# A change to a kernel

A Trainium2 kernel in raw Bass. Each change is traced through the code before it is run; then its result is given, and at the end why.

## The inputs

From the reference program:

~~~python
kernel_name = 'mk_macaron_d2_jaxref_r8_7d0402'
~~~

The reference program's inputs, by name, type and shape:

~~~text
L0_attn_x: float32 [8, 256, 128]
L0_attn_ln_scale: float32 [128]
L0_attn_ln_bias: float32 [128]
L0_attn_W_hidden: float32 [128, 512]
L0_attn_b_hidden: float32 [512]
L0_attn_W_qk: float32 [128, 128]
L0_attn_b_qk: float32 [128]
L0_attn_os_weight: float32 [2, 128]
L0_attn_os_bias: float32 [2, 128]
L0_attn_W_out: float32 [256, 128]
L0_attn_b_out: float32 [128]
L0_ffn_norm_scale: float32 [128]
L0_ffn_w_router: float32 [8, 128]
L0_ffn_w_up: float32 [8, 512, 128]
L0_ffn_w_down: float32 [8, 128, 256]
L1_attn_wq: float32 [128, 64]
L1_attn_bq: float32 [64]
L1_attn_wk: float32 [128, 64]
L1_attn_bk: float32 [64]
L1_attn_wv: float32 [128, 128]
L1_attn_bv: float32 [128]
L1_attn_wo: float32 [128, 128]
L1_attn_bo: float32 [128]
L1_ffn_norm_scale: float32 [128]
L1_ffn_w_router: float32 [8, 128]
L1_ffn_w_up: float32 [8, 704, 128]
L1_ffn_w_down: float32 [8, 128, 352]
~~~

## The kernel

This version passes the check below. Parts that the changes do not touch are left out, as marked.

~~~python
import concourse.bass as bass
from concourse import mybir
from contextlib import ExitStack
F32 = mybir.dt.float32
F32R = mybir.dt.float32r
BF16 = mybir.dt.bfloat16
I32 = mybir.dt.int32
ALU = mybir.AluOpType
ACT = mybir.ActivationFunctionType
AX = mybir.AxisListType
P = 128
NT = 512
TB = NT // P
NB = 4
E = 8
SEQ = 256
HID = 256
HIDDEN = (256, 352)
CHUNKS = (2, 3)
PAD = 32
RING = 6
AHEAD = 4
HEADS, F, G = 16, 4, 8
LAYER = (0, 0, 1, 1)
BIAS = 2 * HID + 2 * P
HUGE = 3.0e38
GROUPS = [[0], [1], [2], [3]]
STEP = [[0, 1, 2, 3], [0, 1, 2, 3], [0, 1, 2, 3], [0, 1, 2, 3]]
NG = len(GROUPS)
GROUP_OF = [[g for b in range(NB) for g in STEP[s] if b in GROUPS[g]] for s in range(4)]
TILES = [(2 * NT * len(g) + E * (P - 1)) // P for g in GROUPS]
CH = [TB * len(g) for g in GROUPS]
PARTS = [(s, g) for s in range(4) for g in STEP[s]]
START = [{}, {}, {}, {}]
SLOTS = 0
for s_, g_ in PARTS:
    START[s_][g_] = SLOTS
    SLOTS += TILES[g_]
LAYER1 = START[2][STEP[2][0]]
PHASE = [(s, g) for s, g in PARTS for _ in range(TILES[g])]
ROUNDS = [(s, g, a, min(4, TILES[g] - a)) for s, g in PARTS for a in range(0, TILES[g], 4)]
END_ROUND = [START[s][g] + a + n for s, g, a, n in ROUNDS]
ROUND_OF = [r for r, (s, g, a, n) in enumerate(ROUNDS) for _ in range(n)]
GATHER = 3
STORE = 3
DOWN = 2
ROWS_AT = 2
LOAD_ROWS = 3
LEAD = 38
LAG = (3, 25, 9, 15, 2)
COMBINE = (((8, 10),),
# ... lines 52 to 54 left out
ATTENTION = (({3: 11, 4: 11, 5: 12, 6: 12, 7: 14, 8: 15, 9: 16, 10: 17, 11: 18, 12: 19, 13: 19, 14: 20, 15: 21},),
             None,
             ({3: 13, 4: 14, 5: 15, 6: 16, 7: 17, 8: 18, 9: 18, 10: 18, 11: 19, 12: 19, 13: 22, 14: 22, 15: 23, 16: 24, 17: 26, 18: 27, 19: 27, 20: 29, 21: 30},),
             None)
ROUTE = (({"stats": 3, "guess": 3, "root": 8, "norm": 8, "skip": 15, "z": 9, "score": 12, "first": 12, "second": 15, "rank": 17, "assign": 17, "weights": 25, "scatter": 23},
          {"stats": 8, "guess": 10, "root": 11, "norm": 16, "skip": 17, "z": 20, "score": 23, "first": 23, "second": 23, "rank": 24, "assign": 24, "weights": 27, "scatter": 30},
# ... lines 61 to 64 left out
WAY = ((1, 2, 0, 0), (0, 0, 0, 0), (0, 0, 0, 0), (0, 0, 0, 0), (0, 0, 0, 0))
SPAN = 60
FIRST_SLOT = -30
END_SLOT = SLOTS + 14
ROUND_AT = [START[s][g] + a - ROWS_AT for s, g, a, n in ROUNDS]
LOAD_AT = [t - LOAD_ROWS for t in ROUND_AT]
def end_of(s, b):
    g = GROUP_OF[max(s, 0)][b]
    late = LAG[s + 1] * GROUPS[g].index(b)
    return (START[0][g] - LEAD if s < 0 else START[s][g] + TILES[g]) + late
def chains(t):
    return [(s, b, t - end_of(s, b)) for s in range(-1, 4) for b in range(NB) if 0 <= t - end_of(s, b) < SPAN]
def t_stages(s, b, o):
    return [j for j, at in ATTENTION[s][WAY[s + 1][b]].items() if at == o]
def route_at(s1, b):
    return ROUTE[s1][WAY[s1][b]]
def combine_at(s, b):
    return COMBINE[s][WAY[s + 1][b]]
# ... lines 83 to 92 left out
UP_TURN = []
for n_, (s_, g_) in enumerate(PHASE):
    UP_TURN += [(n_, "both")] if LAYER[s_] == 0 else [(n_, "gate"), (n_, "up")]
UP_BANK = {turn: q for q, turn in enumerate(UP_TURN)}
LATE = 8
LAST = PARTS[-1]
LATE_AT = START[LAST[0]][LAST[1]] + LATE
LATE_TILES = TILES[LAST[1]] - LATE
LATE_T, LATE_STORE, LATE_LOAD = (LATE_AT - LATE + at for at in (-8, -7, -6))
LATE_MATRIX = [LATE_AT - LATE + at for at in (1, 2, 8, 11, 12, 13, 14)]
LATE_SUM = {SLOTS - 1: (0, 1), SLOTS: (2, 3), SLOTS + DOWN: tuple(range(4, LATE_TILES))}
class Links:
    def __init__(self, eng, sem):
        self.eng, self.sem, self.n = eng, sem, 0
    def __call__(self, ins):
        self.n += 1
        ins.then_inc(self.sem, 1)
        self.eng.wait_ge(self.sem, self.n)
def after(eng, sem, count):
    if count > 0:
        eng.wait_ge(sem, count)
def macaron(nc, x, up0, down0, up1, down1a, down1b, router, norm, att0_w, att0_qk, att0_out, att0_cols,
            att1_w, att1_out, bias_rows, out):
    ctx = ExitStack()
    with ctx:
        def sb(name, cols, dt=F32, rows=P):
            return ctx.enter_context(nc.sbuf_tensor(name, [rows, cols], dt))
        def sem(name):
            return ctx.enter_context(nc.semaphore(name))
        def bank(name):
            return ctx.enter_context(nc.psum_tensor(name, [P, NT], F32))
# ... lines 124 to 128 left out
        X = sb("x_res", NB * NT)
        Z = sb("rms_out", NB * NT)
# ... lines 131 to 136 left out
        R = [region[:, i * NT:(i + 1) * NT] for i in range(8)]
# ... lines 138 to 173 left out
        wsum = sb("w_sum", TB)
        w1 = [sb(f"w_first{b}", TB) for b in range(NB)]
        w2 = [sb(f"w_second{b}", TB) for b in range(NB)]
        pick = [sb(f"picked{g}", CH[g] * 2 * E) for g in range(NG)]
        chosen = [sb(f"chosen{g}", (CH[g] + 1) * E, BF16) for g in range(NG)]
        JT = max(CH)
        over_tile = sb("over_tile", E * JT)
        n_tiles = sb("n_tiles", E)
        end_tile = sb("end_tile", E)
        base = sb("base", E)
        row_of = sb("row_of", max(CH) * E)
        row_pick = sb("row_pick", max(CH) * 2 * E)
        pos_f = sb("rows_of_f", 2 * max(CH))
        rows_1 = sb("rows_from_one", 2 * TB)
        pos = [sb(f"rows_of{g}", CH[g] * 2, I32) for g in range(NG)]
        is_end = sb("is_end", max(TILES) * E)
        eid_f = sb("expert_f", max(TILES))
        eid = [sb(f"expert{g}", TILES[g], I32) for g in range(NG)]
        ident = sb("ident", P)
        ones = sb("ones", P)
# ... lines 194 to 200 left out
        prio = sb("priority", TB * E)
        tile_no = sb("tile_no", max(TILES) * E)
        tile_rows = sb("tile_rows", E * JT)
        zeros = sb("zeros", NT)
        brows = sb("bias_rows", BIAS, BF16, rows=3)
        bias_v, bias_o0, bias_qkv, bias_o1 = (brows[:, a:z] for a, z in ((0, HID), (HID, HID + P), (HID + P, 2 * HID + P), (2 * HID + P, BIAS)))
        wr = sb("router", 2 * E)
        wn = sb("norm", 2)
        w_hid = sb("a0_hidden", 2 * HID)
        w_qk = sb("a0_qk", P)
        w_o0 = sb("a0_out", 2 * P)
        cols0 = sb("a0_cols", 9)
        w_qkv = sb("a1_qkv", 2 * P)
        w_o1 = sb("a1_out", P)
        U = [bank(f"up_gate{i}") for i in range(3)]
        Y = [bank(f"y{i}") for i in range(2)]
        S = [bank(f"side{i}") for i in range(3)]
        xg_d = [nc.dram_tensor(f"rows_dram{g}", [TILES[g] * P, P], F32, kind="Internal").ap() for g in range(NG)]
        y_d = [nc.dram_tensor(f"y_dram{g}", [TILES[g] * P, P], F32, kind="Internal").ap() for g in range(NG)]
        early_d = nc.dram_tensor("y_early", [(LATE + 1) * P, P], F32, kind="Internal").ap()
        late_d = nc.dram_tensor("late_rows_dram", [4 * TB, P], F32, kind="Internal").ap()
        x_loaded = [sem(f"x_loaded{b}") for b in range(NB)]
        norm_loaded = sem("norm_loaded")
        small_loaded = sem("small_loaded")
        up_loaded = [sem(f"up_loaded{i}") for i in range(RING)]
        bias_loaded = sem("bias_loaded")
        down_loaded = sem("down_loaded")
        down1_loaded = sem("down1_loaded")
        zero_stored = [sem(f"zero_stored{g}") for g in range(NG)]
        scattered = [sem(f"scattered{g}") for g in range(NG)]
        rows_loaded = [sem(f"rows_loaded{i}") for i in range(4)]
        y_stored = [sem(f"y_stored{i}") for i in range(4)]
        gathered = [[sem(f"gathered{b}_{h}") for h in range(2)] for b in range(NB)]
        out_stored = sem("out_stored")
        late_stored, late_loaded, early_zero = sem("late_stored"), sem("late_loaded"), sem("early_zero")
        late_ready, late_T, late_copied, late_matrix, late_sum = sem("late_ready"), sem("late_T"), sem("late_copied"), sem("late_matrix"), sem("late_sum")
        zeros_ready = sem("zeros_ready")
        consts, const_base, const_pe = sem("consts"), sem("const_base"), sem("const_pe")
        bias_split = sem("bias_split")
        rows_T, rows_ready, s2_free = sem("rows_T"), sem("rows_ready"), sem("s2_free")
        gate_done, up_done = sem("gate_done"), sem("up_done")
        silu_done, mult_done = sem("silu_done"), sem("mult_done")
        down_done, y_done = sem("down_done"), sem("y_done")
        x_done, combined = [sem(f"x_done{s}") for s in range(4)], sem("combined")
        ln1_var, ln1_rstd = sem("ln1_var"), sem("ln1_rstd")
        yn_ready, ynT_ready, xT_ready = sem("yn_ready"), sem("ynT_ready"), sem("xT_ready")
        proj_ready, proj_used = sem("proj_ready"), sem("proj_used")
        qk_ready, sim_ready, relu_ready, sq_ready = sem("qk_ready"), sem("sim_ready"), sem("relu_ready"), sem("sq_ready")
        av_ready, og_ready, ao_ready = sem("av_ready"), sem("og_ready"), sem("ao_ready")
        qkv_ready, min_ready, v_ready, exp_ready = sem("qkv_ready"), sem("min_ready"), sem("v_ready"), sem("exp_ready")
        phi_ready, kv_ready, hi_ready, lo_ready, kcum_ready, den_used = sem("phi_ready"), sem("kv_ready"), sem("hi_ready"), sem("lo_ready"), sem("kcum_ready"), sem("den_used")
        cum_ready, cum_used = sem("cum_ready"), sem("cum_used")
        att_ready, attT_ready, attT_used = sem("att_ready"), sem("attT_ready"), sem("attT_used")
        b_var, b_rstd, z_ready, skip_done = sem("b_var"), sem("b_rstd"), sem("z_ready"), sem("skip_done")
        onehot_ready = sem("onehot_ready")
        zT_ready, score_ready, d_ready, th_ready = sem("zT_ready"), sem("score_ready"), sem("d_ready"), sem("th_ready")
        chosen_ready, rank_ready, pos_ready, eid_ready = sem("chosen_ready"), sem("rank_ready"), sem("pos_ready"), sem("eid_ready")
        skip_ready, dve_link = sem("skip_ready"), sem("dve_link")
        def xs(t, b, at=0, n=NT):
            return t[:, b * NT + at:b * NT + at + n]
        def tiles(ap, cols=P):
            return ap.rearrange("p (t c) -> p t c", c=cols)
        def over(ap, n):
            return ap.unsqueeze(2).to_broadcast([ap.shape[0], ap.shape[1], n])
        def last_of(s, b):
            return b == GROUPS[GROUP_OF[s][b]][-1]
        def gidx(s, g):
            return PARTS.index((s, g)) + 1
        def turns(s, g):
            return sum(g in STEP[i] for i in range(s + 1))
        block = ctx.enter_context(nc.Block())
        @block.sync
        def _(sp):
            def load_x(b):
                sp.dma_start(tiles(xs(X, b)), x[b * NT:(b + 1) * NT, :].rearrange("(t p) d -> p t d", p=P)).then_inc(x_loaded[b], 16)
            def store_zeros(g):
                view = xg_d[g].rearrange("(p t) d -> p t d", p=P)
                for a in range(0, TILES[g], 4):
                    n = min(4, TILES[g] - a)
                    sp.dma_start(view[:, a:a + n, :], tiles(zeros[:, 0:n * P])).then_inc(zero_stored[g], 16)
            load_x(0)
            sp.dma_start(wn[:, :], norm).then_inc(norm_loaded, 16)
            sp.dma_start(wr[:, :], router).then_inc(norm_loaded, 16)
            sp.wait_ge(zeros_ready, 1)
            store_zeros(0)
            load_x(1)
            sp.dma_start(dn0[:, :], down0).then_inc(down_loaded, 16)
            load_x(2)
            load_x(3)
            sp.dma_start(stage[:, :], bias_rows).then_inc(bias_loaded, 16)
            for dst, src in ((w_hid, att0_w), (w_qk, att0_qk), (w_o0, att0_out), (cols0, att0_cols), (w_qkv, att1_w), (w_o1, att1_out)):
                sp.dma_start(dst[:, :], src).then_inc(small_loaded, 16)
            store_zeros(1)
            def load_rows(r):
                if r == 0:
                    return
                s, g, a, n = ROUNDS[r]
                sp.wait_ge(scattered[g], 16 * 2 * CH[g] * turns(s, g))
                if r >= 4:
                    sp.wait_ge(s2_free, S2_TURN["rows", r - 4])
                sp.dma_start(tiles(xg[r % 4][:, 0:n * P]), xg_d[g][a * P:(a + n) * P, :].rearrange("(t p) d -> p t d", p=P)).then_inc(rows_loaded[r % 4], 16)
            def load_up(n):
                s, g = PHASE[n]
                l = LAYER[s]
                w = 2 * HIDDEN[l]
                a = n - START[s][g]
                if a == 0:
                    sp.wait_ge(eid_ready, gidx(s, g))
                if n >= RING:
                    sp.wait_ge(gate_done, n - RING + 1)
                    after(sp, up_done, n - RING + 1 - LAYER1)
                v = sp.value_load(eid[g][0:1, a:a + 1], min_val=0, max_val=E - 1)
                sp.dma_start(upW[n % RING][:, 0:w], (up0, up1)[l][:, bass.ds(v * w, w)]).then_inc(up_loaded[n % RING], 16)
            def slot(t):
                if 0 <= t + AHEAD < SLOTS:
                    load_up(t + AHEAD)
                for r in range(len(ROUNDS)):
                    s, g, a, n = ROUNDS[r]
                    if (s, g) == LAST and a >= LATE:
                        continue
                    if END_ROUND[r] + (STORE if (s, g) != LAST else 1) - 1 == t:
                        y_to = early_d if (s, g) == LAST else y_d[g]
                        sp.wait_ge(y_done, r + 1)
                        sp.dma_start(y_to[a * P:(a + n) * P, :].rearrange("(t p) d -> p t d", p=P), tiles(ysb[r % 4][:, 0:n * P])).then_inc(y_stored[r % 4], 16)
                for r in range(len(ROUNDS)):
                    if LOAD_AT[r] == t:
                        load_rows(r)
                for g in range(2, NG):
                    if t == 10 * g - 18:
                        store_zeros(g)
                if t == LATE_STORE:
                    sp.wait_ge(late_copied, 1)
                    sp.dma_start(late_d, late_rows[:, :]).then_inc(late_stored, 16)
                if t == LATE_LOAD:
                    sp.wait_ge(late_stored, 16)
                    sp.dma_start(late_all[:, :], late_d.rearrange("a p -> (a p)").unsqueeze(0).to_broadcast([P, 4 * NT])).then_inc(late_loaded, 16)
                if t == 32:
                    sp.dma_start(dn1a[:, :], down1a).then_inc(down1_loaded, 16)
                    sp.dma_start(dn1b[:, :], down1b).then_inc(down1_loaded, 16)
                    sp.dma_start(early_d[LATE * P:, :], zeros[:, 0:P]).then_inc(early_zero, 16)
                for s, b, o in chains(t):
                    if s == 3 and o == combine_at(s, b)[1]:
                        sp.wait_ge(x_done[s], b + 1)
                        sp.dma_start(out[b * NT:(b + 1) * NT, :].rearrange("(t p) d -> p t d", p=P), tiles(xs(X, b))).then_inc(out_stored, 16)
            for t in range(FIRST_SLOT, END_SLOT):
                slot(t)
            sp.wait_ge(out_stored, 16 * NB)
        @block.gpsimd
        def _(pool):
# ... lines 350 to 359 left out
            pool.memset(ones_b[:, :], 1.0)
            pool.memset(mhalf[:, :], -0.5)
            for e in range(E):
                pool.memset(tiles(prio[:, :], E)[:, :, e:e + 1], float(E - e))
            for j in range(max(TILES)):
                pool.memset(tile_no[:, j * E:(j + 1) * E], float(j))
            for j in range(JT):
                pool.memset(tiles(tile_rows[:, :], JT)[:, :, j:j + 1], float(j * P))
            for g in range(NG):
                last = pool.memset(chosen[g][:, CH[g] * E:(CH[g] + 1) * E], 0.0)
            last.then_inc(consts, 1)
            pool.wait_ge(const_base, 5)
            pool.affine_select(out=ident[:, :], in_=ident[:, :], compare_op=ALU.not_equal, fill=1.0, base=0,
                               pattern=[[-1, P]], channel_multiplier=1).then_inc(consts, 1)
            pool.affine_select(out=row1[:, :], in_=row1[:, :], compare_op=ALU.is_gt, fill=0.0, base=0,
                               pattern=[[0, 1]], channel_multiplier=1).then_inc(consts, 1)
            pool.affine_select(out=row2[:, :], in_=row2[:, :], compare_op=ALU.is_gt, fill=0.0, base=-1,
                               pattern=[[0, 1]], channel_multiplier=1).then_inc(consts, 1)
            pool.affine_select(out=tri[:, :], in_=tri[:, :], compare_op=ALU.is_ge, fill=0.0, base=0,
                               pattern=[[1, P]], channel_multiplier=-1).then_inc(consts, 1)
            pool.affine_select(out=before_me[:, :], in_=before_me[:, :], compare_op=ALU.is_gt, fill=0.0, base=0,
                               pattern=[[1, P]], channel_multiplier=-1).then_inc(consts, 1)
            pool.wait_ge(consts, 7)
            pool.tensor_copy(before_b[:, :], before_me[:, :]).then_inc(const_pe, 1)
            def pace(t):
                if 1 < t <= SLOTS:
                    pool.wait_ge(silu_done, t - 1)
            def route(s1, b, o, t):
                k = NB * s1 + b + 1
                g = GROUP_OF[s1][b]
                if o == route_at(s1, b)["root"]:
                    pool.wait_ge(b_var, k)
                    pool.tensor_tensor(b_rs[:, :], b_ve[:, :], mhalf[:, :], ALU.pow).then_inc(b_rstd, 1)
                c = o - route_at(s1, b)["scatter"]
                if last_of(s1, b) and 0 <= c < CH[g]:
                    if c == 0:
                        pool.wait_ge(pos_ready, gidx(s1, g))
                        if turns(s1, g) == 1:
                            pool.wait_ge(zero_stored[g], 16 * ((TILES[g] + 3) // 4))
                    pace(t)
                    for at in (2 * c, 2 * c + 1):
                        pool.indirect_dma_start(out=xg_d[g], out_offset=bass.IndirectOffsetOnAxis(ap=pos[g][:, at:at + 1], axis=0),
                                                in_=xs(Z, GROUPS[g][c // TB], c % TB * P, P), in_offset=None,
                                                bounds_check=TILES[g] * P - 1, oob_is_err=False).then_inc(scattered[g], 16)
            def gather(s, b, o, t):
                g = GROUP_OF[s][b]
                c = o - GATHER
                if (s, g) == LAST:
                    return
                if 0 <= c < TB:
                    if c == 0:
                        for r in range(len(ROUNDS)):
                            if ROUNDS[r][0:2] == (s, g):
                                pool.wait_ge(y_stored[r % 4], 16 * (r // 4 + 1))
                        after(pool, combined, NB * s + b - 1)
                    pace(t)
                    i = TB * GROUPS[g].index(b) + c
                    for k2 in range(2):
                        at = 2 * i + k2
                        pool.indirect_dma_start(out=gath[b % 2][:, (TB * k2 + c) * P:(TB * k2 + c + 1) * P], out_offset=None,
                                                in_=y_d[g], in_offset=bass.IndirectOffsetOnAxis(ap=pos[g][:, at:at + 1], axis=0),
                                                bounds_check=TILES[g] * P - 1, oob_is_err=False).then_inc(gathered[b][c // 2], 16)
            def gather_early(c):
                s, g = LAST
                b = GROUPS[g][0]
                if c == 0:
                    for r in range(len(ROUNDS)):
                        if ROUNDS[r][0:2] == LAST and ROUNDS[r][2] < LATE:
                            pool.wait_ge(y_stored[r % 4], 16 * (r // 4 + 1))
                    pool.wait_ge(early_zero, 16)
                    pool.wait_ge(late_ready, 1)
                    pool.wait_ge(combined, NB * s + b - 1)
                for k2 in range(2):
                    at = 2 * c + k2
                    pool.indirect_dma_start(out=gath[b % 2][:, (TB * k2 + c) * P:(TB * k2 + c + 1) * P], out_offset=None,
                                            in_=early_d, in_offset=bass.IndirectOffsetOnAxis(ap=early_pos[:, at:at + 1], axis=0),
                                            bounds_check=(LATE + 1) * P - 1, oob_is_err=False).then_inc(gathered[b][c // 2], 16)
            def attention(l, j, ka):
                if j == 5:
                    pool.wait_ge(ln1_var, ka + 4 * l)
                    pool.tensor_tensor(a_rs[:, :], a_ve[:, :], mhalf[:, 0:TB], ALU.pow).then_inc(ln1_rstd, 1)
                if l == 1 and j in (13, 14, 15, 16):
                    t = j - 13
                    if t == 0:
                        pool.wait_ge(phi_ready, ka)
                    if t % 2 == 0:
                        pool.wait_ge(v_ready, 2 * ka - 1 + t // 2)
                    kk = R[0][:, t * P + 64:(t + 1) * P].rearrange("p (h f) -> p h f", f=F)
                    vv = R[1][:, t * P:(t + 1) * P].rearrange("p (h g) -> p h g", g=G)
                    pool.tensor_tensor(R[3 + t].rearrange("p (h f g) -> p h f g", f=F, g=G),
                                       kk.unsqueeze(3).to_broadcast([P, HEADS, F, G]),
                                       vv.unsqueeze(2).to_broadcast([P, HEADS, F, G]), ALU.mult).then_inc(kv_ready, 1)
            def slot(t):
                for s, b, o in chains(t):
                    if s in (0, 2):
                        for j in t_stages(s, b, o):
                            attention(s // 2, j, b + 1)
                    if s < 3:
                        route(s + 1, b, o, t)
                    if s >= 0:
                        gather(s, b, o, t)
                if 0 <= t - LATE_AT - GATHER < TB:
                    gather_early(t - LATE_AT - GATHER)
# ... lines 463 to 465 left out
        def _(act):
            def store_y(r):
                n = ROUNDS[r][3]
                act.wait_ge(down_done, r + 1)
                if r >= 4:
                    act.wait_ge(y_stored[r % 4], 16 * (r // 4))
                act.activation(ysb[r % 4][:, 0:n * P], Y[r % 2][:, 0:n * P], ACT.Copy).then_inc(y_done, 1)
            def silu(n):
                l = LAYER[PHASE[n][0]]
                w = CHUNKS[l] * P
                act.wait_ge(gate_done, n + 1)
                src = U[UP_BANK[n, "both" if l == 0 else "gate"] % 3][:, 0:w]
                act.activation(hid[n % 4][:, 0:w], src, ACT.Silu).then_inc(silu_done, 1)
            def rows(r):
                s, g, a, n = ROUNDS[r]
                act.wait_ge(rows_T, r + 1)
                act.activation(xgT[r % 3][:, 0:n * P], S[2][:, 0:n * P], ACT.Copy, scale=wn[:, LAYER[s]:LAYER[s] + 1]).then_inc(s2_free, 1)
            def route(s1, b, o):
                l = LAYER[s1]
                k = NB * s1 + b + 1
                if o == route_at(s1, b)["z"]:
                    act.wait_ge(zT_ready, k)
                    act.activation(zT[:, :], S[2][:, :], ACT.Copy, scale=wn[:, l:l + 1]).then_inc(s2_free, 1)
                if o == route_at(s1, b)["skip"] + 1:
                    act.wait_ge(z_ready, k)
                    act.wait_ge(skip_ready, k)
                    for c in range(TB):
                        last = act.activation(xs(X, b, c * P, P), xs(X, b, c * P, P), ACT.Identity, scale=b_mul[:, c:c + 1], bias=b_add[:, c:c + 1])
                    last.then_inc(skip_done, 1)
                if o == route_at(s1, b)["rank"]:
                    act.wait_ge(d_ready, k)
                    if l == 0:
                        act.activation(th[:, 0:TB], lg[:, 0:TB], ACT.Tanh, scale=0.5).then_inc(th_ready, 1)
                    else:
                        act.activation(th[:, :], lg[:, :], ACT.Tanh, scale=0.5).then_inc(th_ready, 1)
            def attention(l, j, ka):
                if j == 7:
                    act.wait_ge(ynT_ready, ka + 4 * l)
                    if l == 0:
                        act.activation(xT[:, :], S[1][:, :], ACT.Identity, scale=cols0[:, 0:1], bias=cols0[:, 1:2]).then_inc(xT_ready, 1)
                    else:
                        act.activation(xT[:, :], S[1][:, :], ACT.Copy).then_inc(xT_ready, 1)
                if l == 0:
                    for i in {8: (0, 1), 9: (2, 3), 10: (4,)}.get(j, ()):
                        act.wait_ge(proj_ready, 5 * ka - 4 + i)
                        dst, src, bias = ((R[0], S[0], cols0[:, 2:3]), (R[2], S[1], cols0[:, 3:4]), (R[3], S[0], cols0[:, 4:5]),
                                          (R[4], S[1], 0.0), (R[5], S[0], 0.0))[i]
                        act.activation(dst, src[:, :], ACT.Silu, bias=bias).then_inc(proj_used, 1)
                    if j in (11, 12):
                        q = j - 11
                        act.wait_ge(sim_ready, 2 * ka - 1 + q)
                        act.activation(R[6 + q], S[1 - q][:, :], ACT.Relu, scale=1.0 / SEQ).then_inc(relu_ready, 1)
                else:
                    if j in (10, 13):
                        q = (j - 10) // 3
                        if q == 0:
                            act.wait_ge(min_ready, 2 * ka - 1)
                        else:
                            act.wait_ge(phi_ready, ka)
                        act.activation(tiles(R[1][:, q * SEQ:(q + 1) * SEQ]), tiles(S[q][:, :], 2 * P)[:, :, P:2 * P], ACT.Copy).then_inc(v_ready, 1)
                    if j == 11:
                        act.wait_ge(min_ready, 2 * ka)
                        act.activation(R[2], R[2], ACT.Exp).then_inc(exp_ready, 1)
                        act.activation(spare[:, 1:2], ones[:, 0:1], ACT.Silu)
                    if j in (13, 14, 15, 16):
                        t = j - 13
                        act.wait_ge(kv_ready, 4 * ka - 3 + t)
                        act.activation(kv_hi[t][:, :], R[3 + t], ACT.Copy).then_inc(hi_ready, 1)
                    if j == 20:
                        act.wait_ge(attT_ready, ka)
                        act.activation(R[1], S[1][:, :], ACT.Copy).then_inc(attT_used, 1)
            def slot(t):
                if 0 <= t < SLOTS:
                    silu(t)
                if t == LATE_T:
# ... lines 541 to 562 left out
        def _(dve):
            link = Links(dve, dve_link)
            def mult(n):
                l = LAYER[PHASE[n][0]]
                w = CHUNKS[l] * P
                dve.wait_ge(silu_done, n + 1)
                if l == 0:
                    u = U[UP_BANK[n, "both"] % 3][:, w:2 * w]
                else:
                    dve.wait_ge(up_done, n + 1 - LAYER1)
                    u = U[UP_BANK[n, "up"] % 3][:, 0:w]
                h = hid[n % 4][:, 0:w]
                dve.tensor_tensor(h, u, h, ALU.mult).then_inc(mult_done, 1)
            def stats(b, st):
                for t in range(TB):
                    last = dve.bn_stats(st[:, 6 * t:6 * t + 6], xs(X, b, t * P, P))
                link(last)
            def variance(st, mv, ve, eps2, first):
                for t in range(TB):
                    last = dve.bn_aggr(mv[:, 2 * t:2 * t + 2], st[:, 6 * t:6 * t + 6])
                link(last)
                var = mv[:, 1:2 * TB:2]
                ins = dve.tensor_scalar(ve[:, 0:TB], var, 1e-5, None, ALU.add)
                if eps2 is not None:
                    link(ins)
                    both = ve[:, TB:2 * TB] if first else ve[:, 0:TB]
                    ins = dve.scalar_tensor_tensor(both, ve[:, 0:TB], eps2, var, ALU.mult, ALU.add)
                return ins
            def normalise(dst, b, mv, rs):
                for c in range(TB):
                    last = dve.tensor_scalar(dst[:, c * P:(c + 1) * P], xs(X, b, c * P, P), mv[:, 2 * c:2 * c + 1], rs[:, c:c + 1],
                                             ALU.subtract, ALU.mult)
                return last
            def combine(s, b, o):
                for h in range(2):
                    if o != combine_at(s, b)[h]:
                        continue
                    dve.wait_ge(gathered[b][h], 16 * TB * (s + 1))
                    if h == 0:
                        dve.wait_ge(skip_done, NB * s + b + 1)
                    for k2, wk in ((0, w1[b]), (1, w2[b])):
                        for c in (2 * h, 2 * h + 1):
                            last = dve.scalar_tensor_tensor(xs(X, b, c * P, P), gath[b % 2][:, (TB * k2 + c) * P:(TB * k2 + c + 1) * P], wk[:, c:c + 1],
                                                            xs(X, b, c * P, P), ALU.mult, ALU.add)
                        if k2 == 0:
                            link(last)
                    if h == 0:
                        link(last)
                        continue
                    last.then_inc(combined, 1)
                    dve.wait_ge(combined, NB * s + b + 1)
                    if (s, GROUP_OF[s][b]) == LAST:
                        dve.wait_ge(late_sum, 1)
                        dve.tensor_tensor(xs(X, b), xs(X, b), S[0][:, :], ALU.add).then_inc(x_done[s], 1)
                    elif s in (1, 3):
                        dve.memset(spare[:, 0:1], 0.0).then_inc(x_done[s], 1)
            def route(s1, b, o):
                l = LAYER[s1]
                k = NB * s1 + b + 1
                g = GROUP_OF[s1][b]
                c0 = TB * GROUPS[g].index(b)
                v = lambda t: tiles(t[:, :], E)
                picked = pick[g][:, :].rearrange("p (c k e) -> p c k e", k=2, e=E)
                oh1, oh2 = (picked[:, c0:c0 + TB, i, :] for i in range(2))
                at = route_at(s1, b)
                if o == at["stats"]:
                    if s1 == 0:
                        dve.wait_ge(x_loaded[b], 16)
                    else:
                        dve.wait_ge(x_done[s1 - 1], b + 1)
                    stats(b, b_st)
                if o == at["guess"]:
                    variance(b_st, b_mv, b_ve, 1e-6, True).then_inc(b_var, 1)
                mu = b_mv[:, 0:2 * TB:2]
                if o == at["norm"]:
                    dve.wait_ge(b_rstd, k)
                    normalise(xs(Z, b), b, b_mv, b_rs[:, TB:2 * TB]).then_inc(z_ready, 1)
                if o == at["skip"]:
                    after(dve, skip_done, k - 1)
                    dve.tensor_scalar(b_mul[:, :], b_rs[:, 0:TB], 0.5, 1.0, ALU.mult, ALU.add)
# ... lines 643 to 672 left out
                if o == route_at(s1, b)["weights"]:
                    weights(l, b, k)
                    if (s1, g) == LAST:
                        link(dve.tensor_reduce(late_no[:, LATE_TILES:], before_me[:, :].unsqueeze(1), AX.X, ALU.add))
                        for j in range(LATE_TILES):
                            last = dve.tensor_scalar(late_no[:, j:j + 1], late_no[:, LATE_TILES:], -1.0, float((LATE + j + 1) * P - 1), ALU.mult, ALU.add)
                        link(last)
                        dve.tensor_copy(late_cols[:, 2 * TB:3 * TB], w1[b][:, :])
                        dve.tensor_copy(late_cols[:, 3 * TB:], w2[b][:, :]).then_inc(late_ready, 1)
            def late_tile(j):
                if j == 0:
                    dve.wait_ge(late_loaded, 16)
                m = late_m[j][:, :]
                dve.scalar_tensor_tensor(m, late_all[:, 0:NT], late_no[:, j:j + 1], late_all[:, 2 * NT:3 * NT], ALU.is_equal, ALU.mult)
                after(dve, late_matrix, j)
                link(dve.scalar_tensor_tensor(late_m2[:, :], late_all[:, NT:2 * NT], late_no[:, j:j + 1], late_all[:, 3 * NT:], ALU.is_equal, ALU.mult))
                dve.tensor_tensor(m, m, late_m2[:, :], ALU.add).then_inc(late_matrix, 1)
            def assign(s1, b, o):
                g = GROUP_OF[s1][b]
                picked = pick[g][:, :].rearrange("p (c k e) -> p c k e", k=2, e=E)
                if o == route_at(s1, b)["assign"] and last_of(s1, b):
                    n = CH[g]
                    t = TILES[g]
                    dve.wait_ge(rank_ready, gidx(s1, g))
                    total = S[2][:, n * E:(n + 1) * E]
# ... lines 698 to 710 left out
                    if (s1, g) == LAST:
                        dve.tensor_scalar(early_pos[:, :], pos_f[:, 0:2 * n], float(LATE * P), None, ALU.min)
                        dve.tensor_copy(late_cols[:, 0:2 * TB].rearrange("p (k c) -> p k c", c=TB), pos_f[:, 0:2 * n].rearrange("p (c k) -> p k c", k=2))
                    ended = tiles(is_end[0:1, 0:t * E], E)
                    link(dve.tensor_tensor(ended, end_tile[0:1, :].unsqueeze(1).to_broadcast([1, t, E]), tiles(tile_no[0:1, 0:t * E], E), ALU.is_le))
                    link(dve.tensor_reduce(eid_f[0:1, 0:t], ended, AX.X, ALU.add))
                    dve.tensor_scalar(eid[g][0:1, :], eid_f[0:1, 0:t], float(E - 1), None, ALU.min).then_inc(eid_ready, 1)
                    if s1 == 0 and b == 0:
                        onehot()
            def onehot():
                link(dve.tensor_scalar(rows_1[:, :], pos_f[:, 0:2 * TB], 1.0, None, ALU.add))
                for c in range(TB):
                    last = dve.tensor_scalar(R[c], R[4], rows_1[:, 2 * c:2 * c + 1], None, ALU.is_equal)
                link(last)
                for c in range(TB):
                    last = dve.scalar_tensor_tensor(R[c], R[4], rows_1[:, 2 * c + 1:2 * c + 2], R[c], ALU.is_equal, ALU.add)
                last.then_inc(onehot_ready, 1)
            def weights(l, b, k):
# ... lines 729 to 732 left out
                else:
# ... lines 734 to 737 left out
                    link(dve.reciprocal(wsum[:, :], wsum[:, :]))
                    link(dve.tensor_scalar(w1[b][:, :], wsum[:, :], 0.5, None, ALU.mult))
                    link(dve.tensor_tensor(w2[b][:, :], w1[b][:, :], lg[:, TB * E:TB * (E + 1)], ALU.mult))
            def attention(l, s, j, b, ka):
# ... lines 742 to 747 left out
                if j == 4:
                    variance(a_st, a_mv, a_ve, 1e-5 if l == 0 else None, False).then_inc(ln1_var, 1)
                if j == 6:
                    dve.wait_ge(ln1_rstd, ka + 4 * l)
# ... lines 752 to 769 left out
                else:
                    if j in (9, 10):
                        q = j - 9
                        dve.wait_ge(qkv_ready, 2 * ka - 1 + q)
                        dve.tensor_scalar(tiles(R[2][:, q * SEQ:(q + 1) * SEQ]), tiles(S[q][:, :], 2 * P)[:, :, 0:P], 0.0, None,
                                          ALU.min).then_inc(min_ready, 1)
                    if j == 12:
# ... lines 777 to 781 left out
                    if j == 15:
# ... lines 783 to 785 left out
                        link(dve.tensor_reduce(den[:, :], kden[:, :].rearrange("p (a f) -> p a f", f=F), AX.X, ALU.add))
                        link(dve.tensor_scalar(den[:, :], den[:, :], 1e-6, None, ALU.add))
                        link(dve.reciprocal(rden[:, :], den[:, :]))
                    if j in (16, 17, 18, 19):
# ... lines 790 to 801 left out
                    if j == 21:
                        dve.wait_ge(ao_ready, NB + ka)
                        dve.tensor_tensor(xs(X, b), xs(X, b), S[0][:, :], ALU.add).then_inc(x_done[s], 1)
            def slot(t):
                if 0 <= t < SLOTS:
                    mult(t)
                for j in range(LATE_TILES):
# ... lines 809 to 831 left out
        def _(pe):
            def claim(kind, *key):
                after(pe, s2_free, S2_TURN[(kind, *key)] - 1)
            held = {}
            def down(n):
# ... lines 837 to 848 left out
                if l == 1:
                    last = pe.matmul(y, hid[n % 4][0:96, 2 * P:3 * P], dn1b[:, bass.ds(v * P, P)], start=False, stop=True)
                if n + 1 == END_ROUND[r]:
                    last.then_inc(down_done, 1)
            def bank_free(q):
                if q < 3:
                    return
                n, kind = UP_TURN[q - 3]
                if kind == "gate":
                    pe.wait_ge(silu_done, n + 1)
                else:
                    pe.wait_ge(mult_done, n + 1)
            def up(n):
# ... lines 862 to 878 left out
                if l == 0:
                    q = UP_BANK[n, "both"]
                    bank_free(q)
                    for i, at in enumerate((w, w + P, 0, P)):
                        last = pe.matmul(U[q % 3][:, i * P:(i + 1) * P], upW[n % RING][:, at:at + P], rows_, start=True, stop=True)
                    last.then_inc(gate_done, 1)
                else:
                    for kind, at, done in (("gate", w, gate_done), ("up", 0, up_done)):
                        q = UP_BANK[n, kind]
                        bank_free(q)
                        for c in range(3):
                            last = pe.matmul(U[q % 3][:, c * P:(c + 1) * P], upW[n % RING][:, at + c * P:at + (c + 1) * P], rows_, start=True, stop=True)
                        last.then_inc(done, 1)
            def rows(r):
# ... lines 893 to 905 left out
            def route(s1, b, o):
                l = LAYER[s1]
                k = NB * s1 + b + 1
                g = GROUP_OF[s1][b]
                if o == route_at(s1, b)["z"]:
                    pe.wait_ge(z_ready, k)
                    claim("z", s1, b)
                    for t in range(TB):
                        last = pe.transpose(S[2][:, t * P:(t + 1) * P], xs(Z, b, t * P, P), ident[:, :])
                    last.then_inc(zT_ready, 1)
                if o == route_at(s1, b)["score"]:
                    claim("score", s1, b)
                    for t in range(TB):
                        last = pe.matmul(S[2][:, t * E:(t + 1) * E], zT[:, t * P:(t + 1) * P], wr[:, l * E:(l + 1) * E], start=True, stop=True)
                    last.then_inc(score_ready, 1)
                if o == route_at(s1, b)["rank"] and last_of(s1, b):
                    n = CH[g]
                    pe.wait_ge(chosen_ready, k)
                    claim("rank", s1, b)
                    pe.matmul(S[2][:, 0:(n + 1) * E], before_b[:, :], chosen[g][:, :], start=True, stop=False)
                    for c in range(n):
                        col = chosen[g][:, c * E:(c + 1) * E].unsqueeze(1).to_broadcast([P, n - c, E])
                        last = pe.matmul(tiles(S[2][:, (c + 1) * E:(n + 1) * E], E), ones_b[:, :], col, start=False, stop=(c == n - 1))
                    last.then_inc(rank_ready, 1)
            def attention(l, j, ka):
# ... lines 931 to 938 left out
                if l == 0:
# ... lines 940 to 947 left out
                    if j in (9, 10):
                        q = j - 9
                        pe.wait_ge(proj_used, 5 * ka - 3 + q)
                        pe.matmul(tiles(S[1 - q][:, :], HID), ones_b[0:3, :], bias_v.unsqueeze(1).to_broadcast([3, 2, HID]), start=True, stop=False)
                        for t in range(2):
                            last = pe.matmul(S[1 - q][:, t * HID:(t + 1) * HID], xT[:, (2 * q + t) * P:(2 * q + t + 1) * P], w_hid[:, 0:HID], start=False, stop=(t == 1))
                        last.then_inc(proj_ready, 1)
                    if j in (10, 11):
# ... lines 956 to 970 left out
                    if j == 15:
                        pe.wait_ge(og_ready, 2 * ka)
                        pe.matmul(tiles(S[1][:, :]), ones_b[0:3, :], bias_o0.unsqueeze(1).to_broadcast([3, TB, P]), start=True, stop=False)
                        for t in range(TB):
                            for c in range(2):
                                last = pe.matmul(S[1][:, t * P:(t + 1) * P], R[2 + c][:, t * P:(t + 1) * P], w_o0[:, c * P:(c + 1) * P], start=False, stop=(t == TB - 1 and c == 1))
                        last.then_inc(ao_ready, 1)
                else:
                    if j in (8, 9):
                        q = j - 8
                        pe.wait_ge(xT_ready, NB + ka)
                        pe.matmul(tiles(S[q][:, :], 2 * P), ones_b[0:3, :], bias_qkv.unsqueeze(1).to_broadcast([3, 2, 2 * P]), start=True, stop=False)
                        for t in range(2):
                            last = pe.matmul(S[q][:, t * 2 * P:(t + 1) * 2 * P], xT[:, (2 * q + t) * P:(2 * q + t + 1) * P], w_qkv[:, :], start=False, stop=(t == 1))
                        last.then_inc(qkv_ready, 1)
                    if j == 14:
                        pe.wait_ge(phi_ready, ka)
                        o = S[0][:, 0:TB * 64].rearrange("p (q t c) -> p t q c", t=2, c=64)
                        k_of = R[0].rearrange("p (q t c) -> p t q c", t=2, c=P)
                        pe.matmul(tiles(S[0][:, 0:TB * 64], 64), tri[:, :], tiles(R[0])[:, :, 64:P], start=True, stop=False)
                        pe.matmul(o[:, 1], ones[:, :], k_of[:, 0, :, 64:P], start=False, stop=True).then_inc(kcum_ready, 1)
                    if j in (15, 16, 17, 18):
                        t = j - 15
# ... lines 994 to 1000 left out
                        o = S[(t + 1) % 2][:, :]
                        pe.matmul(o, tri_r[:, :], kv_hi[t][:, :], start=True, stop=False)
                        last = pe.matmul(o, tri_r[:, :], kv_lo[t][:, :], start=False, stop=(t % 2 == 0))
                        if t % 2:
                            pe.matmul(o, ones_r[:, :], kv_hi[t - 1][:, :], start=False, stop=False)
                            last = pe.matmul(o, ones_r[:, :], kv_lo[t - 1][:, :], start=False, stop=True)
                        last.then_inc(cum_ready, 1)
                    if j == 20:
# ... lines 1009 to 1012 left out
                    if j == 21:
                        pe.wait_ge(attT_used, ka)
                        pe.matmul(tiles(S[0][:, :]), ones_b[0:3, :], bias_o1.unsqueeze(1).to_broadcast([3, TB, P]), start=True, stop=False)
                        for t in range(TB):
                            last = pe.matmul(S[0][:, t * P:(t + 1) * P], R[1][:, t * P:(t + 1) * P], w_o1[:, :], start=False, stop=(t == TB - 1))
                        last.then_inc(ao_ready, 1)
            def late(j):
                r = ROUND_OF[LATE_AT + j]
                a = (LATE + j) % 4
                if j == 0:
                    pe.wait_ge(late_copied, 1)
# ... lines 1024 to 1032 left out
            def slot(t):
# ... lines 1034 to 1037 left out
                if t == LATE_T:
                    pe.wait_ge(x_done[2], NB)
                    pe.wait_ge(late_ready, 1)
                    pe.transpose(S[0][0:4 * TB, 0:P], late_cols[:, :], ident[:, :]).then_inc(late_T, 1)
# ... lines 1042 to 1057 left out
_OUTS = [((8, 256, 128), "float32")]
def kernel(**inputs):
# ... lines 1060 to 1063 left out
    def up(w):
        e, h2, d = w.shape
        return w.transpose(2, 0, 1).reshape(d, e * h2)
    def down(w, first, rows, chunks):
        part = w[:, :, first:first + rows * chunks]
        e, d, _ = part.shape
        return part.transpose(2, 0, 1).reshape(chunks, rows, e, d).transpose(1, 2, 0, 3).reshape(rows, -1)
    def cols(*vectors):
        return np.stack(vectors, axis=1)
# ... lines 1073 to 1094 left out
    for name, a in arrays.items():
        a = np.ascontiguousarray(a)
        feed[f"in_{name}"] = a
        args.append(nc.dram_tensor(f"in_{name}", a.shape, mybir.dt.from_np(a.dtype), kind="ExternalInput").ap())
    args.append(nc.dram_tensor("out", [2048, P], F32, kind="ExternalOutput").ap())
# ... lines 1100 to 1103 left out
~~~

## The check

Each version is built for the chip and then run in the instruction-level simulator with its race detector on. The run must end, and the outputs must be finite and agree with the reference within bounds. A version can fail by a data race, a semaphore race, a deadlock, NaN or inf, wrong values, a read of memory that it has not written, or a refusal by the build. The simulator fills memory that was never written with NaN and refuses most reads of bytes that still belong to an earlier tile.

## Change 1, to the kernel above

~~~diff
--- before.py
+++ after.py
@@ -227,10 +227,10 @@
         down_loaded = sem("down_loaded")
         down1_loaded = sem("down1_loaded")
         zero_stored = [sem(f"zero_stored{g}") for g in range(NG)]
-        scattered = [sem(f"scattered{g}") for g in range(NG)]
+        scattered = [[sem(f"scattered{g}_{k}") for k in range(2)] for g in range(NG)]
         rows_loaded = [sem(f"rows_loaded{i}") for i in range(4)]
         y_stored = [sem(f"y_stored{i}") for i in range(4)]
-        gathered = [[sem(f"gathered{b}_{h}") for h in range(2)] for b in range(NB)]
+        gathered = [[[sem(f"gathered{b}_{h}_{k}") for k in range(2)] for h in range(2)] for b in range(NB)]
         out_stored = sem("out_stored")
         late_stored, late_loaded, early_zero = sem("late_stored"), sem("late_loaded"), sem("early_zero")
         late_ready, late_T, late_copied, late_matrix, late_sum = sem("late_ready"), sem("late_T"), sem("late_copied"), sem("late_matrix"), sem("late_sum")
@@ -295,7 +295,8 @@
                 if r == 0:
                     return
                 s, g, a, n = ROUNDS[r]
-                sp.wait_ge(scattered[g], 16 * 2 * CH[g] * turns(s, g))
+                sp.wait_ge(scattered[g][0], 16 * CH[g] * turns(s, g))
+                sp.wait_ge(scattered[g][1], 16 * CH[g] * turns(s, g))
                 if r >= 4:
                     sp.wait_ge(s2_free, S2_TURN["rows", r - 4])
                 sp.dma_start(tiles(xg[r % 4][:, 0:n * P]), xg_d[g][a * P:(a + n) * P, :].rearrange("(t p) d -> p t d", p=P)).then_inc(rows_loaded[r % 4], 16)
@@ -381,9 +382,10 @@
                                pattern=[[1, P]], channel_multiplier=-1).then_inc(consts, 1)
             pool.wait_ge(consts, 7)
             pool.tensor_copy(before_b[:, :], before_me[:, :]).then_inc(const_pe, 1)
-            def pace(t):
-                if 1 < t <= SLOTS:
-                    pool.wait_ge(silu_done, t - 1)
+            flight = [None, None]
+            def lane_free(k):
+                if flight[k] is not None:
+                    pool.wait_ge(*flight[k])
             def route(s1, b, o, t):
                 k = NB * s1 + b + 1
                 g = GROUP_OF[s1][b]
@@ -396,11 +398,13 @@
                         pool.wait_ge(pos_ready, gidx(s1, g))
                         if turns(s1, g) == 1:
                             pool.wait_ge(zero_stored[g], 16 * ((TILES[g] + 3) // 4))
-                    pace(t)
-                    for at in (2 * c, 2 * c + 1):
+                    for k2 in range(2):
+                        at = 2 * c + k2
+                        lane_free(k2)
                         pool.indirect_dma_start(out=xg_d[g], out_offset=bass.IndirectOffsetOnAxis(ap=pos[g][:, at:at + 1], axis=0),
                                                 in_=xs(Z, GROUPS[g][c // TB], c % TB * P, P), in_offset=None,
-                                                bounds_check=TILES[g] * P - 1, oob_is_err=False).then_inc(scattered[g], 16)
+                                                bounds_check=TILES[g] * P - 1, oob_is_err=False).then_inc(scattered[g][k2], 16)
+                        flight[k2] = (scattered[g][k2], 16 * (CH[g] * (turns(s1, g) - 1) + c + 1))
             def gather(s, b, o, t):
                 g = GROUP_OF[s][b]
                 c = o - GATHER
@@ -412,13 +416,14 @@
                             if ROUNDS[r][0:2] == (s, g):
                                 pool.wait_ge(y_stored[r % 4], 16 * (r // 4 + 1))
                         after(pool, combined, NB * s + b - 1)
-                    pace(t)
                     i = TB * GROUPS[g].index(b) + c
                     for k2 in range(2):
                         at = 2 * i + k2
+                        lane_free(k2)
                         pool.indirect_dma_start(out=gath[b % 2][:, (TB * k2 + c) * P:(TB * k2 + c + 1) * P], out_offset=None,
                                                 in_=y_d[g], in_offset=bass.IndirectOffsetOnAxis(ap=pos[g][:, at:at + 1], axis=0),
-                                                bounds_check=TILES[g] * P - 1, oob_is_err=False).then_inc(gathered[b][c // 2], 16)
+                                                bounds_check=TILES[g] * P - 1, oob_is_err=False).then_inc(gathered[b][c // 2][k2], 16)
+                        flight[k2] = (gathered[b][c // 2][k2], 16 * (2 * s + c % 2 + 1))
             def gather_early(c):
                 s, g = LAST
                 b = GROUPS[g][0]
@@ -431,9 +436,11 @@
                     pool.wait_ge(combined, NB * s + b - 1)
                 for k2 in range(2):
                     at = 2 * c + k2
+                    lane_free(k2)
                     pool.indirect_dma_start(out=gath[b % 2][:, (TB * k2 + c) * P:(TB * k2 + c + 1) * P], out_offset=None,
                                             in_=early_d, in_offset=bass.IndirectOffsetOnAxis(ap=early_pos[:, at:at + 1], axis=0),
-                                            bounds_check=(LATE + 1) * P - 1, oob_is_err=False).then_inc(gathered[b][c // 2], 16)
+                                            bounds_check=(LATE + 1) * P - 1, oob_is_err=False).then_inc(gathered[b][c // 2][k2], 16)
+                    flight[k2] = (gathered[b][c // 2][k2], 16 * (2 * s + c % 2 + 1))
             def attention(l, j, ka):
                 if j == 5:
                     pool.wait_ge(ln1_var, ka + 4 * l)
@@ -597,7 +604,8 @@
                 for h in range(2):
                     if o != combine_at(s, b)[h]:
                         continue
-                    dve.wait_ge(gathered[b][h], 16 * TB * (s + 1))
+                    for k2 in range(2):
+                        dve.wait_ge(gathered[b][h][k2], 16 * 2 * (s + 1))
                     if h == 0:
                         dve.wait_ge(skip_done, NB * s + b + 1)
                     for k2, wk in ((0, w1[b]), (1, w2[b])):
~~~

### Trace

**1. The hunks in order.**
- Declarations: `scattered` goes from 4 semaphores to a 4×2 table; `gathered` goes from 4×2 to 4×2×2.
- `load_rows` on SP: one wait becomes two, one for each lane.
- Pool: `pace` is removed; `flight` and `lane_free` are added.
- `route`: the scatters into `xg_d[g]` increment `scattered[g][k2]`, with a lane wait before each and a `flight` record after.
- `gather`: `pace(t)` goes; the gathers into `gath[b % 2]` increment `gathered[b][c // 2][k2]`.
- `gather_early`: the same, reading `early_d`.
- `combine` on DVE: two waits of `16 * 2 * (s + 1)` replace one of `16 * TB * (s + 1)`.

**2. Constants and semaphore supply.** `GROUPS` holds one batch each, so `CH[g]` = 4, `TILES[g]` = (1024 + 1016)//128 = 15, `turns(s, g)` = s + 1 and `SLOTS` = 240. Each group has four rounds of 4, 4, 4 and 3 tiles. The change adds 4 + 8 = 12 semaphores. The printed declarations come to roughly 120, and the Trainium skill's overview gives 256 per NeuronCore, so supply is not the question. Names such as `scattered0_1` and `gathered3_1_0` are distinct. No tensor is added.

**3. Do the scatter counts match?** Each c in 0..3 issues one DMA per lane.
- s1 = 0, c = 0: `16 * (CH[g] * (turns(s1, g) - 1) + c + 1)` = 16, which is the semaphore's first increment.
- s1 = 0, c = 3: 64.
- s1 = 2, c = 1: 16·(8+2) = 160. Ten DMAs have gone to that lane's semaphore by then.
- s1 = 3, c = 3: 256.

SP waits for 16·4·(s+1), which is 64, 128, 192, 256 on each lane. That equals the total at the end of each stage. The old 16·2·4·(s+1) was the sum of the two. The counts agree.

**4. Do the gather counts match?** `gathered[b][c // 2][k2]` gets c = 0, 1 for h = 0 and c = 2, 3 for h = 1, so two DMAs per stage.
- s = 0, c = 0: 16·1. c = 1: 16·2. c = 2: the other half's semaphore, 16·1.
- s = 2, c = 3: 16·(4+1+1) = 96.
- s = 3, b = 3 runs through `gather_early`, since `gather` returns for `LAST`: c = 3 gives 16·8 = 128.

DVE waits for 32, 64, 96, 128 for the four stages. Every total is reachable and equals all of that stage's writes.

**5. Can a wait be met by the wrong increments?** The Trainium skill's DMA page warns that two DMAs in flight on one semaphore can fill each other's count. The new intermediate waits would suffer if two shared a semaphore. Each semaphore belongs to one k2, and before every DMA of that lane stands `lane_free(k2)`, which waits for the full count of the previous one. Example: the gather for c = 1 in lane 0 waits for c = 0's 16 on the same semaphore before its increment can begin. At a change of chain, `flight[k2]` holds the other batch's or scatter's semaphore; interleaving in a slot does not matter because `flight` is updated in emission order. One DMA per lane is in flight, so each threshold has only one set of increments that meets it.

**6. Can the new waits hang?** `flight` starts as `[None, None]`, so the first call emits nothing. Every later wait names a DMA already issued earlier in Pool's stream. That DMA's own waits precede it in the stream, and a DMA engine does not wait on semaphores. No edge leads from an issued DMA back to Pool's next instruction. The removed `silu_done` waits only take edges away.

**7. What did `pace` order? Scatter into `xg_d[g]` against earlier reads.** Stage s1's scatter now has no `silu_done` wait. Does SP's load for stage s1−1 still precede it? `pool.wait_ge(pos_ready, gidx(s1, g))` needs the new routing, whose `stats` waits for `x_done[s1 - 1]`. Behind that lie the combine, both gathered lanes, the four `y_stored` waits, `down_done`, and the matmuls on the rows loaded. Part of `rows` and `up` is left out, but the chain of row load to result passes through them. For the first turn, `zero_stored[g]` at 16·4 = 64 matches the four DMAs of `store_zeros`. The order stands without pace.

**8. Scatter source Z.** DVE rewrites `xs(Z, b)` in the next stage's `norm`. Before it, rounds of this stage must have been loaded, and each load waits for both lanes' totals. Round 0 returns early in `load_rows`, but rounds 1 to 3 of the same group carry the two waits and their results enter `y_stored` before the gather. Both lines are printed.

**9. Gather destination `gath[b % 2]`.** The prior reader is the combine two batches back. For s = 1, b = 0 the wait is `combined` ≥ 3, which is batch 2 of stage 0, same parity. For b = 1 it is 4, batch 3. For `gather_early` it is 14, which is stage 3, batch 1. For s = 0, b = 0 and 1 no earlier combine exists. These waits remain; `pace` was not the guard.

**10. Gather source and offsets.** `y_d[g]` is read after `y_stored[r % 4]` ≥ 16·(r//4+1) for r of that group, four residues, one each. The next stage's store into `y_d[g]` is behind that stage's scatter and so behind the combine, which awaited both k2 lanes. `pos[g]` is rewritten by the next assign, behind the same combine. `early_pos` keeps its `late_ready` wait, and `early_d` keeps `early_zero`.

**11. Combine.** The k2 loop of waits runs before the first read of `gath` in either half. For h = 1, slices c = 2, 3 are read under both lanes' h = 1 semaphores. The later `for k2, wk` reuses the name harmlessly.

**12. Other Pool work freed by the removal.** The `pow` into `b_rs` waits for `b_var`; the `pow` into `a_rs` waits for `ln1_var`; the product into `R[3 + t]` waits for `phi_ready` and `v_ready`. Does an older reader of `b_rs` need pace? `norm` and `skip` read it on DVE, the engine that later raises `b_var` for the next k; VectorE is strict FIFO, and `variance` contains links before that increment. `R[3 + t]` has its ACT reader raising `hi_ready`; the DVE consumer lines are partly left out. No printed line makes `pace` the guard there.

**13. Queue load.** The DMA count and descriptors per DMA are unchanged, and at most two are outstanding by Pool's waits. That tightens SWDGE use. The operands of the indirect DMAs are unchanged.

**14. Weighing.** No count disagrees, no wait can be filled by another DMA, and no cycle arises. The riskiest new access is a later-stage scatter into `xg_d[g]` and read of Z without pacing. It is closed by `pool.wait_ge(pos_ready, gidx(s1, g))` together with the two SP waits on `scattered[g][0]` and `[1]`. What is left is the chance of an omitted user of the old names. The forecast is a pass.

Verdict before the run: it passes the check (chance of passing: 92 in 100).

### Result

The version passed the check. It also gave the right result on a Trainium2 chip.

## Why change 1 passed

A near version failed with a semaphore race:

~~~text
SemaphoreRace: Pool (I-4205) waits for semaphore $119 scattered0 >= 16, which can be met by Pool (I-4199) (incremented it to 16) and also by Pool (I-4202) (incremented it to 32): on hardware the wait may pass after either.
~~~

From that version to this one (the hunks that bear on the fault; 2 others are left out):

~~~diff
--- before.py
+++ after.py
@@ -228,8 +228,8 @@
         down1_loaded = sem("down1_loaded")
         zero_stored = [sem(f"zero_stored{g}") for g in range(NG)]
-        scattered = [sem(f"scattered{g}") for g in range(NG)]
+        scattered = [[sem(f"scattered{g}_{k}") for k in range(2)] for g in range(NG)]
         rows_loaded = [sem(f"rows_loaded{i}") for i in range(4)]
         y_stored = [sem(f"y_stored{i}") for i in range(4)]
-        gathered = [[sem(f"gathered{b}_{h}") for h in range(2)] for b in range(NB)]
+        gathered = [[[sem(f"gathered{b}_{h}_{k}") for k in range(2)] for h in range(2)] for b in range(NB)]
         out_stored = sem("out_stored")
         late_stored, late_loaded, early_zero = sem("late_stored"), sem("late_loaded"), sem("early_zero")
@@ -382,10 +383,8 @@
             pool.wait_ge(consts, 7)
             pool.tensor_copy(before_b[:, :], before_me[:, :]).then_inc(const_pe, 1)
-            flights = []
-            def in_flight(sem, count):
-                flights.append((sem, count))
-            def wait_for_second_last():
-                for sem, count in flights[-2:-1]:
-                    pool.wait_ge(sem, count)
+            flight = [None, None]
+            def lane_free(k):
+                if flight[k] is not None:
+                    pool.wait_ge(*flight[k])
             def route(s1, b, o, t):
                 k = NB * s1 + b + 1
@@ -400,10 +399,11 @@
                         if turns(s1, g) == 1:
                             pool.wait_ge(zero_stored[g], 16 * ((TILES[g] + 3) // 4))
-                    for at in (2 * c, 2 * c + 1):
-                        wait_for_second_last()
+                    for k2 in range(2):
+                        at = 2 * c + k2
+                        lane_free(k2)
                         pool.indirect_dma_start(out=xg_d[g], out_offset=bass.IndirectOffsetOnAxis(ap=pos[g][:, at:at + 1], axis=0),
                                                 in_=xs(Z, GROUPS[g][c // TB], c % TB * P, P), in_offset=None,
-                                                bounds_check=TILES[g] * P - 1, oob_is_err=False).then_inc(scattered[g], 16)
-                        in_flight(scattered[g], 16 * (2 * CH[g] * (turns(s1, g) - 1) + at + 1))
+                                                bounds_check=TILES[g] * P - 1, oob_is_err=False).then_inc(scattered[g][k2], 16)
+                        flight[k2] = (scattered[g][k2], 16 * (CH[g] * (turns(s1, g) - 1) + c + 1))
             def gather(s, b, o, t):
                 g = GROUP_OF[s][b]
@@ -420,9 +420,9 @@
                     for k2 in range(2):
                         at = 2 * i + k2
-                        wait_for_second_last()
+                        lane_free(k2)
                         pool.indirect_dma_start(out=gath[b % 2][:, (TB * k2 + c) * P:(TB * k2 + c + 1) * P], out_offset=None,
                                                 in_=y_d[g], in_offset=bass.IndirectOffsetOnAxis(ap=pos[g][:, at:at + 1], axis=0),
-                                                bounds_check=TILES[g] * P - 1, oob_is_err=False).then_inc(gathered[b][c // 2], 16)
-                        in_flight(gathered[b][c // 2], 16 * (TB * s + 2 * (c % 2) + k2 + 1))
+                                                bounds_check=TILES[g] * P - 1, oob_is_err=False).then_inc(gathered[b][c // 2][k2], 16)
+                        flight[k2] = (gathered[b][c // 2][k2], 16 * (2 * s + c % 2 + 1))
             def gather_early(c):
                 s, g = LAST
@@ -437,9 +437,9 @@
                 for k2 in range(2):
                     at = 2 * c + k2
-                    wait_for_second_last()
+                    lane_free(k2)
                     pool.indirect_dma_start(out=gath[b % 2][:, (TB * k2 + c) * P:(TB * k2 + c + 1) * P], out_offset=None,
                                             in_=early_d, in_offset=bass.IndirectOffsetOnAxis(ap=early_pos[:, at:at + 1], axis=0),
-                                            bounds_check=(LATE + 1) * P - 1, oob_is_err=False).then_inc(gathered[b][c // 2], 16)
-                    in_flight(gathered[b][c // 2], 16 * (TB * s + 2 * (c % 2) + k2 + 1))
+                                            bounds_check=(LATE + 1) * P - 1, oob_is_err=False).then_inc(gathered[b][c // 2][k2], 16)
+                    flight[k2] = (gathered[b][c // 2][k2], 16 * (2 * s + c % 2 + 1))
             def attention(l, j, ka):
                 if j == 5:
~~~

The riskiest place is the wait that Pool now makes before each indirect DMA. In this version `flight[k2]` records a semaphore that only lane `k2` increments, and `lane_free(k2)` waits for that lane's last DMA before the next is issued. At c = 1, the wait for `scattered[g][0]` at 16 can be met by one DMA only, because the lane's second is not yet issued. Gathers follow the same rule: `gathered[b][c // 2][k2]` reaches 16, then 32, in stage 0.

The near version kept one `scattered[g]` for both DMAs of a pair. `wait_for_second_last()` took `flights[-2:-1]`, so before the third scatter Pool waited for `scattered0 >= 16` with the first two both in flight. The message names that wait, I-4205, and the two increments, I-4199 to 16 and I-4202 to 32. The arithmetic of the counts was right, but either DMA could supply them.

The deciding rule is stated by the message. The Trainium skill's DMA page gives the hardware reason: DMAs in flight on one semaphore can fill each other's count, so each in-flight slot needs its own. SP and DVE now wait for both lanes, `16 * CH[g] * turns(s, g)` and `16 * 2 * (s + 1)`, which are the full totals.

The trace in hindsight. The forecast was right, and step 5 decided it: one DMA per lane is in flight, and no semaphore serves both lanes. Recounted, steps 3 and 4 hold: 16, 64, 160, 256 for scatters; 16, 32, 16, 96, 128 for gathers. Steps 2 and 9 also hold: 12 added semaphores, and `combined` at 3, 4 and 14.

Steps 7, 8 and 10 rested partly on left-out lines of `rows`, `up`, `down` and the layer 0 attention; step 12 on left-out readers of `R[3 + t]`.

The pass settles, for the simulator, the doubt whether removing `pace` exposed `xg_d`, Z or `gath`, and whether an old name had an omitted user. The chip's right result is reported separately.

To carry over. When a throttle waits for an older DMA while a newer one is still in flight, check that the two increment different semaphores, or that the newer one's increment is ordered after the older one's; a correct running count on a shared one does not by itself say which DMA landed.
